# A change to a kernel

A Trainium2 kernel in raw Bass. Each change is traced through the code before it is run; then its result is given, and at the end why.

## The inputs

From the reference program:

~~~python
kernel_name = 'mk_decoder_postln_d4_seqx_r4_c4b520'
~~~

The reference program's inputs, by name, type and shape:

~~~text
x: float32 [8, 256, 256]
ctx_1024: float32 [8, 77, 256]
L0_attn_qkv_w: float32 [256, 768]
L0_attn_qkv_b: float32 [768]
L0_attn_w1_write: float32 [256, 64]
L0_attn_w2_write: float32 [256, 64]
L0_attn_w1_read: float32 [256, 64]
L0_attn_w2_read: float32 [256, 64]
L0_attn_kv_geo_w: float32 [256, 512]
L0_attn_out_w: float32 [256, 256]
L0_attn_out_b: float32 [256]
L0_attn_kv_gate: float32 []
L0_attn_mem_scale: float32 [16]
L0_attn_decay_logits: float32 [16]
L0_xattn_ln1_w: float32 [256]
L0_xattn_ln1_b: float32 [256]
L0_xattn_ln2_w: float32 [256]
L0_xattn_ln2_b: float32 [256]
L0_xattn_Wq: float32 [256, 1024]
L0_xattn_Wkv: float32 [256, 2048]
L0_xattn_Wo: float32 [1024, 256]
L0_ffn_router_w: float32 [256, 8]
L0_ffn_w1: float32 [8, 256, 256]
L0_ffn_w2: float32 [8, 256, 256]
L0_ffn_shared_gate_up: float32 [256, 512]
L0_ffn_shared_down: float32 [256, 256]
L0_ffn_shared_gate_w: float32 [256, 1]
L1_attn_Wq: float32 [256, 256]
L1_attn_bq: float32 [256]
L1_attn_Wk: float32 [256, 256]
L1_attn_bk: float32 [256]
L1_attn_Wv: float32 [256, 256]
L1_attn_bv: float32 [256]
L1_xattn_ln1_g: float32 [256]
L1_xattn_ln1_b: float32 [256]
L1_xattn_ln2_g: float32 [256]
L1_xattn_ln2_b: float32 [256]
L1_xattn_Wq: float32 [256, 1024]
L1_xattn_Wkv: float32 [256, 2048]
L1_xattn_Wo: float32 [1024, 256]
L1_ffn_expert_sel: float32 [16, 256]
L1_ffn_keys: float32 [16, 256, 64]
L1_ffn_values: float32 [16, 64, 256]
L1_ffn_route_scale: float32 [1]
L2_attn_Wq_w: float32 [256, 256]
L2_attn_Wq_b: float32 [256]
L2_attn_Wk_w: float32 [256, 256]
L2_attn_Wk_b: float32 [256]
L2_attn_Wv_w: float32 [256, 256]
L2_attn_Wv_b: float32 [256]
L2_attn_Wo_w: float32 [256, 256]
L2_attn_Wo_b: float32 [256]
L2_xattn_Wq: float32 [256, 256]
L2_xattn_bq: float32 [256]
L2_xattn_Wk: float32 [256, 256]
L2_xattn_bk: float32 [256]
L2_xattn_Wv: float32 [256, 256]
L2_xattn_bv: float32 [256]
L2_xattn_Wp: float32 [256, 256]
L2_xattn_bp: float32 [256]
L2_ffn_rhs: float32 [256, 256]
L3_attn_W_in: float32 [1024, 256]
L3_attn_b_in: float32 [1024]
L3_attn_W_gate: float32 [512, 256]
L3_attn_b_gate: float32 [512]
L3_attn_W_out: float32 [256, 512]
L3_attn_b_out: float32 [256]
L3_attn_A_log: float32 [512, 16]
L3_attn_B_mat: float32 [512, 16]
L3_attn_C_mat: float32 [512, 16]
L3_attn_D_vec: float32 [512]
L3_xattn_Wq: float32 [256, 256]
L3_xattn_bq: float32 [256]
L3_xattn_Wk: float32 [256, 256]
L3_xattn_bk: float32 [256]
L3_xattn_Wv: float32 [256, 256]
L3_xattn_bv: float32 [256]
L3_xattn_Wo: float32 [256, 256]
L3_xattn_bo: float32 [256]
L3_ffn_gate_w: float32 [256, 8]
L3_ffn_w1: float32 [8, 256, 1024]
L3_ffn_w2: float32 [8, 1024, 256]
~~~

## The kernel

This version passes the check below. Parts that the changes do not touch are left out, as marked.

~~~python
from contextlib import ExitStack
import numpy as np
import concourse.bass as bass
from concourse import mybir
F32 = mybir.dt.float32
BF16 = mybir.dt.bfloat16
I32 = mybir.dt.int32
U32 = mybir.dt.uint32
ALU = mybir.AluOpType
ACT = mybir.ActivationFunctionType
AX = mybir.AxisListType
P = 128
B = 8
T = 256
D = 256
C = D // P
TT = T // P
N = B * T
H = 16
HU = 4
HT = P // 16
LW = P // H
CTX = 77
EPS = 1e-5
MASKED = -1e30
BANK = 512
# ... lines 27 to 43 left out
def columns(parts):
    at, out = 0, {}
# ... lines 46 to 49 left out
CONST = columns([("ident", 128), ("causal", 128), ("causal_t", 128), ("block", 128), ("tri", 128), ("ones", 128),
# ... lines 51 to 55 left out
PACK = [
# ... lines 57 to 73 left out
def part(image, table, name, chunks=None):
    at, n = table[name]
    v = image[:, at:at + n]
    return v.rearrange("p (c n) -> p c n", c=chunks) if chunks else v
def tail_dve(nc, S, dve, meanwhile=None):
    for tt in range(TT):
        nc.vector.bn_stats(S.bst[:, tt, :], S.ysb[:, tt, :])
    dve.drain()
    for tt in range(TT):
        last = nc.vector.bn_aggr(S.mv[:, tt, :], S.bst[:, tt, :])
# ... lines 84 to 90 left out
    for tt in range(TT):
        last = nc.vector.tensor_scalar(S.yn[:, tt, :], S.ysb[:, tt, :], S.mv[:, tt, 0:1], S.rstd[:, tt:tt + 1],
                                       ALU.subtract, ALU.mult)
# ... lines 94 to 111 left out
        for tt in range(TT):
# ... lines 113 to 115 left out
def tail_act(nc, S, act, slot, b):
# ... lines 117 to 119 left out
    nc.scalar.activation(S.x_t[:, :, bass.ds(b * T, T)],
                         S.O[:, slot, :].rearrange("p (c t) -> p c t", c=C), ACT.Copy).then_inc(S.o_free[slot], 1)
def pool_residual(nc, S, pool, b, bias=None):
# ... lines 123 to 128 left out
        for tt in range(TT):
            last = nc.gpsimd.tensor_tensor(S.xres[:, tt, :], S.x_nat[:, bass.ds(b * TT + tt, 1), :].rearrange("p a d -> p (a d)"), bias, ALU.add)
        last.then_inc(S.xres_ready, 1)
def dve_output(nc, S, dve, slot, meanwhile=None):
# ... lines 133 to 136 left out
    nc.vector.tensor_tensor(S.ysb[:], S.O[:, slot, :].rearrange("p (t d) -> p t d", t=TT), S.xres[:], ALU.add)\
        .then_inc(S.o_free[slot], 1)
    dve.drain().then_inc(S.xres_free, 1)
    tail_dve(nc, S, dve, meanwhile)
def sync_x(nc, S, sp, b):
    sp.wait_ge(S.xc_free, 1)
    sp.sem_inc(S.xc_free, -1)
    sp.dma_start(S.xc[:, :, 1:1 + T], S.x_t[:, :, bass.ds(b * T, T)]).then_inc(S.xc_ready, 16)
def prefetch(nc, S, sp, k):
# ... lines 146 to 154 stand in the diff
            pe.sem_inc(S.pt_ready, -2)
            pe.wait_ge(S.o_free[o_slot(u - 1)], 1)
            pe.sem_inc(S.o_free[o_slot(u - 1)], -1)
            product(u - 1).then_inc(S.o_full, 1)
        if u < n_units:
            pe.wait_ge(S.p_ready, 1)
            pe.sem_inc(S.p_ready, -1)
            transposes(u, 0).then_inc(S.t_full, 1)
            transposes(u, 1).then_inc(S.t_full_act, 1)
        if u in beside:
            beside[u]()
def dve_maxima(S, dve, row_max, u):
    dve.wait_ge(S.s_full, 1)
    dve.sem_inc(S.s_full, -1)
    row_max(u).then_inc(S.max_ready, 1)
def dve_units(nc, S, dve, n_units, row_max, evacuate, normalise, beside):
    def norm(u):
        dve.wait_ge(S.o_full, 1)
        dve.sem_inc(S.o_full, -1)
        normalise(u)
    for u in range(n_units):
        if u + 1 < n_units:
            dve_maxima(S, dve, row_max, u + 1)
        if u >= 1:
            norm(u - 1)
        dve.wait_ge(S.t_full, 1)
        dve.sem_inc(S.t_full, -1)
        evacuate(u).then_inc(S.pt_ready, 1)
        if u in beside:
            beside[u]()
    norm(n_units - 1)
def act_exps(S, act, exps, u):
    act.wait_ge(S.max_ready, 1)
    act.sem_inc(S.max_ready, -1)
    exps(u).then_inc(S.p_ready, 1)
def act_units(nc, S, act, n_units, exps, evacuate, beside):
    for u in range(n_units):
        if u >= 1:
            act_exps(S, act, exps, u)
        act.wait_ge(S.t_full_act, 1)
        act.sem_inc(S.t_full_act, -1)
        evacuate(u).then_inc(S.pt_ready, 1)
        if u in beside:
            beside[u]()
def attention16(nc, S, k, scale, mask=None, cross=False, out=True, geometry=False):
    W, TB = S.arena[k % 2], PACK[k]
    units = [(qt, g) for qt in range(TT) for g in range(H // HU)]
    NU = len(units)
# ... lines 203 to 210 left out
    def o_slot(u):
        return (1 + u) % 2
    with ExitStack() as ctx:
        def sb(name, shape, dt=F32):
            return ctx.enter_context(nc.sbuf_tensor(f"{name}_{k}", shape, dt))
        q_t = sb("q_t", [P, C, T])
        k_own = sb("k_own", [P, C, HT, key_tiles * kn])
# ... lines 218 to 226 left out
        if geometry:
            lines = sb("lines", [P, TT, 2, 2, 192])
# ... lines 229 to 231 left out
            line_pad = sb("line_pad", [P, TT, 2, H, LW])
            kv = sb("kv", [P, TT, 2, H, DH16])
            geo = sb("geo", [P, TT, 2, H, DH16])
            inc2 = prob
            lines_own = k_own[:].rearrange("p c h n -> p (c h) n")
            lines_read = sb("lines_read", [P, T])
# ... lines 238 to 243 left out
        def _(sp):
            prefetch(nc, S, sp, k + 1)
            with sp.Fori(0, B) as b:
                sync_x(nc, S, sp, b)
                if cross:
                    sp.dma_start(cc[:], S.ctx_t[:, :, bass.ds(b * CTX, CTX)]).then_inc(S.xc_ready, 16)
            sp.wait_ge(S.xc_free, 1)
        @block.tensor
        def _(pe):
# ... lines 253 to 267 left out
            def scores(u):
                qt, g = units[u]
# ... lines 270 to 282 left out
            def transposes(u, half):
                qt, g = units[u]
# ... lines 285 to 297 left out
            def product(u):
                qt, g = units[u]
                keys = key_range(qt)
                if u == NU - 1:
                    pe.sem_inc(S.t_free[0], 1)
                    pe.sem_inc(S.t_free[1], 1)
                for t in range(4):
                    for i, key in enumerate(keys):
                        last = nc.tensor.matmul(S.O[:, o_slot(u), t * VA16:(t + 1) * VA16],
                                                prob_t[0:kn, u % 2, t // 2, i, t % 2, :], v[0:kn, key, g * HU + t, :],
# ... lines 308 to 315 stand in the diff
            def keys(t):
                if t == 0:
                    pe.wait_ge(S.r_free[1], 1)
                    pe.sem_inc(S.r_free[1], -1)
                wk = part(W, TB, "wk", C)
                for c in range(C):
                    last = nc.tensor.matmul(S.R[:, 1, t * BANK:t * BANK + key_tiles * kn], wk[:, c, t * P:(t + 1) * P], src[:, c, :],
                                            start=(c == 0), stop=(c == C - 1))
                last.then_inc(S.k_full if t == 0 else S.k_full_act, 1)
            def values():
                pe.wait_ge(S.t_free[0], 1)
                pe.sem_inc(S.t_free[0], -1)
                wv = part(W, TB, "wv", C)
                for i in range(key_tiles):
                    for c in range(C):
                        last = nc.tensor.matmul(S.T[0:kn, 0, i * D:(i + 1) * D], src[:, c, i * kn:(i + 1) * kn],
                                                wv[:, c, :], start=(c == 0), stop=(c == C - 1))
# ... lines 333 to 359 stand in the diff
                for rw, full in ((0, S.lt_full), (1, S.lr_full)):
# ... lines 361 to 377 stand in the diff
                    for at, t, m in heads_of(u):
                        last = nc.tensor.matmul(S.R[:, (1 + u) % 2, at], lines_read[:, qt * P:(qt + 1) * P],
                                                lines_own[:, g * HU + t:g * HU + t + m, 0:n], start=True, stop=True)
                    last.then_inc(S.inc_full, 1)
            def gated_keys_transposed():
                pe.wait_ge(S.k_nat_ready, 1)
                pe.sem_inc(S.k_nat_ready, -1)
                for c in range(C):
                    pe.wait_ge(S.t_free[c], 1)
                    pe.sem_inc(S.t_free[c], -1)
# ... lines 388 to 394 stand in the diff
                pe.sem_inc(S.t_free[1], -1)
                pe.sem_inc(S.t_free[0], 1)
                pe.sem_inc(S.t_free[1], 1)
            def first_scores():
# ... lines 399 to 402 left out
                if not geometry:
                    pe.wait_ge(S.k_sb, 1)
                    pe.sem_inc(S.k_sb, -1)
                scores(0).then_inc(S.s_full, 1)
                scores(1).then_inc(S.s_full, 1)
            def output(amid=None):
                pe.wait_ge(S.o_free[1], 1)
                pe.sem_inc(S.o_free[1], -1)
                if not out:
                    if amid:
                        amid()
                    return
                pe.wait_ge(S.o_free[0], 1)
                pe.sem_inc(S.o_free[0], -1)
                for qt in range(TT):
                    for c in range(C):
                        last = nc.tensor.transpose(S.O[:, 1, (qt * C + c) * P:(qt * C + c + 1) * P],
                                                   attn[:, qt, c * P:(c + 1) * P], S.ident)
                last.then_inc(S.at_full, 1)
                if amid:
                    amid()
                pe.wait_ge(S.o_free[1], 1)
                pe.sem_inc(S.o_free[1], -1)
                for qt in range(TT):
                    for c in range(C):
                        last = nc.tensor.matmul(S.O[:, 0, qt * D:(qt + 1) * D], attn_t[:, qt, c, :], wo[:, c, :],
# ... lines 429 to 443 stand in the diff
                values()
# ... lines 445 to 462 stand in the diff
        def _(act):
            act.wait_ge(S.weights_ready[k], 16)
            def exps(u):
                n = len(key_range(units[u][0])) * kn
                for t in range(HU):
                    last = nc.scalar.activation(prob[:, u % 2, t * n:(t + 1) * n], S.R[:, u % 2, t * n:(t + 1) * n], ACT.Exp,
                                                bias=neg_max[:, u % 2, t:t + 1])
                return last
            def evacuate(u):
                n = len(key_range(units[u][0]))
                return nc.scalar.activation(prob_t[0:kn, u % 2, 1, 0:n, :, :].rearrange("p i t q -> p (i t q)"),
                                            S.T[0:kn, 1, 0:2 * n * P], ACT.Copy)
            if geometry:
                nc.scalar.activation(log_decay[:], part(W, TB, "decay"), ACT.Exp, scale=-1.0).then_inc(S.setup_act, 1)
# ... lines 477 to 479 left out
                act.drain()
                for h in range(H):
# ... lines 482 to 508 stand in the diff
                    act.wait_ge(S.inc_free, 1)
                    act.sem_inc(S.inc_free, -1)
# ... lines 511 to 519 stand in the diff
                act.sem_inc(S.xc_free, 1)
                for h in range(HT):
                    nc.scalar.activation(k_own[:, 1, h, :], S.R[:, 1, BANK:BANK + key_tiles * kn], ACT.Identity,
                                         bias=bk_own[:, h:h + 1], scale=part(S.const, CONST, "head")[:, h:h + 1])
                act.drain().then_inc(S.k_sb, 1)
            def attention_transposed():
                if out:
                    act.wait_ge(S.at_full, 1)
                    act.sem_inc(S.at_full, -1)
# ... lines 529 to 550 stand in the diff
                    keys()
                    act_exps(S, act, exps, 0)
                    tail_act(nc, S, act, 1, b)
            act_units(nc, S, act, NU, exps, evacuate, {})
            attention_transposed()
            tail_act(nc, S, act, 1, B - 1)
            if geometry:
# ... lines 558 to 560 left out
        def _(dve):
# ... lines 562 to 564 left out
            def row_max(u):
# ... lines 566 to 569 left out
            def evacuate(u):
                n = len(key_range(units[u][0]))
                return nc.vector.tensor_copy(prob_t[0:kn, u % 2, 0, 0:n, :, :].rearrange("p i t q -> p (i t q)"), S.T[0:kn, 0, 0:2 * n * P])
            def normalise(u):
                qt, g = units[u]
# ... lines 575 to 577 left out
                nc.vector.tensor_tensor(attn[:, qt, g * HU * DH16:(g + 1) * HU * DH16].rearrange("p (t d) -> p t d", t=HU),
                                        o[:, :, 0:DH16], rec[:, u % 2, :].unsqueeze(2).to_broadcast([P, 4, DH16]), ALU.mult)\
                    .then_inc(S.o_free[o_slot(u)], 1)
            if geometry:
# ... lines 582 to 591 left out
                nc.vector.tensor_tensor(decay_w[:], decay_w[:],
                                        part(S.const, CONST, "past").unsqueeze(1).to_broadcast([P, H, T]), ALU.mult)
            dve.drain()
            def queries():
                dve.wait_ge(S.q_full, 1)
                dve.sem_inc(S.q_full, -1)
                for t in range(C):
# ... lines 599 to 604 stand in the diff
                dve.sem_inc(S.k_full, -1)
                nc.vector.scalar_tensor_tensor(
# ... lines 607 to 617 stand in the diff
                bv = part(W, TB, "bv").rearrange("p (h d) -> p h d", h=H)
                for i in range(key_tiles):
                    last = nc.vector.tensor_tensor(v[0:kn, i, :, 0:DH16],
# ... lines 621 to 634 stand in the diff
                    nc.vector.tensor_tensor(prods[:, tt, :, :, :].rearrange("p w a n -> p w (a n)"),
                                            lines[:, tt, :, 0, :], lines[:, tt, :, 1, :], ALU.mult)
                dve.drain()
                flat = line[:].rearrange("p t w h i -> p (t w) (h i)")
                both = prods[:].rearrange("p t w a n -> p (t w) a n")
                nc.vector.tensor_tensor(flat, both[:, :, 0, :], both[:, :, 1, :], ALU.subtract)
                dve.drain()
                nc.vector.tensor_tensor(both[:, :, 0, :], flat, flat, ALU.mult)
                dve.drain()
                nc.vector.tensor_reduce(norm2[:].rearrange("p t w h -> p (t w) h"),
                                        both[:, :, 0, :].rearrange("p a (h i) -> p a h i", i=6), AX.X, ALU.add)\
                    .then_inc(S.norm_sum, 1)
            def unit_lines():
# ... lines 648 to 652 left out
                dve.drain()
                for tt in range(TT):
                    for rw in range(2):
# ... lines 656 to 667 stand in the diff
                    dve.sem_inc(S.inc_ready, -1)
                    for t in range(HU):
                        h = g * HU + t
                        last = nc.vector.tensor_tensor_reduce(
                            inc2[:, u % 2, t * n:(t + 1) * n], inc2[:, u % 2, t * n:(t + 1) * n], decay_w[:, h, T - n:T], 1.0, 0.0,
                            ALU.mult, ALU.add, mem[:, qt, h:h + 1])
                    last.then_inc(S.inc_free, 1)
                dve.drain()
                nc.vector.tensor_tensor(mem[:], mem[:],
                                        part(W, TB, "mem_scale").unsqueeze(1).to_broadcast([P, TT, H]), ALU.mult)\
                    .then_inc(S.mem_ready, 1)
                dve.wait_ge(S.gate_exp, 1)
                dve.sem_inc(S.gate_exp, -1)
                nc.vector.tensor_scalar(mem[:], mem[:], 1.0, None, ALU.add)
                dve.drain()
                nc.vector.reciprocal(mem[:], mem[:])
                dve.drain()
                nc.vector.tensor_scalar(mem[:], mem[:], part(W, TB, "kv_gate"), None, ALU.mult)
                dve.drain()
                for a in range(2):
                    for tt in range(TT):
                        gate = mem[:, tt, :].unsqueeze(2).to_broadcast([P, H, DH16])
                        nc.vector.tensor_tensor(geo[:, tt, a, :, :], geo[:, tt, a, :, :], gate, ALU.mult)
                dve.drain()
                for tt in range(TT):
                    nc.vector.tensor_tensor(v[:, tt, :, 0:DH16], kv[:, tt, 1, :, :], geo[:, tt, 1, :, :], ALU.add)
                for tt in range(TT):
                    last = nc.vector.tensor_tensor(kv[:, tt, 0, :, :], kv[:, tt, 0, :, :], geo[:, tt, 0, :, :], ALU.add)
                last.then_inc(S.k_nat_ready, 1)
            def output(meanwhile=None):
                if out:
                    dve_output(nc, S, dve, 0, meanwhile)
                else:
                    dve.drain()
                    dve.wait_ge(S.xres_ready, 1)
                    dve.sem_inc(S.xres_ready, -1)
                    nc.vector.tensor_tensor(S.ysb[:], attn[:], S.xres[:], ALU.add)
                    dve.drain().then_inc(S.xres_free, 1)
# ... lines 706 to 728 stand in the diff
                else:
                    values()
                    keys()
                    output(first_maxima)
            dve_units(nc, S, dve, NU, row_max, evacuate, normalise, {})
            output()
        @block.gpsimd
        def _(pool):
            pool.wait_ge(S.weights_ready[k], 16)
            def roots():
                if geometry:
# ... lines 740 to 742 left out
                    nc.gpsimd.tensor_tensor(flat, flat, part(S.const, CONST, "half"), ALU.pow).then_inc(S.norm_root, 1)
# ... lines 744 to 753 left out
def perceiver(nc, S, k):
    W, TB = S.arena[k % 2], PACK[k]
    HP = H // 2
    units = [(qt, hp) for qt in range(TT) for hp in range(HP)]
    NU = len(units)
    LATENTS = 4
    KC = [(0, P, CTX), (1, P, CTX + P), (2, CTX, 0)]
    LC = [(t, min(P, B * CTX - t * P)) for t in range(-(-B * CTX // P))]
    def o_slot(u):
        return u % 2
    with ExitStack() as ctx:
        def sb(name, shape, dt=F32):
            return ctx.enter_context(nc.sbuf_tensor(f"{name}_{k}", shape, dt))
# ... lines 767 to 784 left out
        def _(sp):
# ... lines 786 to 788 left out
            with sp.Fori(0, B) as b:
                sp.wait_ge(S.ctx_nt_ready, 1)
                sp.sem_inc(S.ctx_nt_ready, -1)
                sp.dma_start(keys_in[:, :, 0:CTX], ctx_nt[:, :, bass.ds(b * CTX, CTX)]).then_inc(S.xc_ready, 16)
# ... lines 793 to 795 left out
        def _(pe):
# ... lines 797 to 806 left out
            def scores(u):
                qt, hp = units[u]
# ... lines 809 to 824 left out
            def product(u):
                qt, hp = units[u]
# ... lines 827 to 843 left out
            def queries(j):
                if j == 0:
                    pe.wait_ge(S.lat_t_ready, 1)
                    pe.sem_inc(S.lat_t_ready, -1)
                pe.wait_ge(S.r_free[j], 1)
                pe.sem_inc(S.r_free[j], -1)
                for i in range(4):
                    for c in range(C):
                        last = nc.tensor.matmul(S.R[:, j, i * T:(i + 1) * T], wq[:, c, (4 * j + i) * P:(4 * j + i + 1) * P],
                                                keys_in[:, c, CTX:XK], start=(c == 0), stop=(c == C - 1))
                last.then_inc(S.q_full, 1)
            def keys(first):
                if first == 0:
                    pe.wait_ge(S.xc_ready, 16)
                    pe.sem_inc(S.xc_ready, -16)
                for j in range(first, first + 2):
# ... lines 860 to 865 left out
                    last.then_inc(S.k_full, 1)
# ... lines 867 to 888 left out
            def output():
                pe.wait_ge(S.t_free[0], 1)
                pe.sem_inc(S.t_free[0], -1)
                pe.wait_ge(S.t_free[1], 1)
                pe.sem_inc(S.t_free[1], -1)
                pe.sem_inc(S.t_free[0], 1)
                pe.sem_inc(S.t_free[1], 1)
                for qt in range(TT):
                    for c in range(XI // P):
                        last = nc.tensor.matmul(S.O[:, 0, qt * D:(qt + 1) * D], attn_t[:, c, qt * P:(qt + 1) * P], wo[:, c, :],
                                                start=(c == 0), stop=(c == XI // P - 1))
                last.then_inc(S.y_full, 1)
# ... lines 901 to 909 left out
            beside = {LATENTS + 2: latents, NU - 2: lambda: queries(0), NU - 1: lambda: queries(1), NU: lambda: keys(0)}
# ... lines 911 to 930 left out
        def _(act):
# ... lines 932 to 939 left out
            def exps(u):
# ... lines 941 to 944 left out
            def evacuate(u):
# ... lines 946 to 985 left out
        def _(dve):
# ... lines 987 to 1007 left out
            def row_max(u):
# ... lines 1009 to 1011 left out
            def evacuate(u):
                nc.vector.tensor_copy(prob_t[:, u % 2, 0, 0:2, :].rearrange("p c q -> p (c q)"), S.T[:, 0, 0:2 * P])
                return nc.vector.tensor_copy(prob_t[0:CTX, u % 2, 0, 2, :], S.T[0:CTX, 0, 2 * P:3 * P])
            def normalise(u):
                qt, hp = units[u]
# ... lines 1017 to 1041 left out
            def queries(j):
                dve.wait_ge(S.q_full, 1)
                dve.sem_inc(S.q_full, -1)
                nc.vector.tensor_scalar(q_t[:, 4 * j:4 * j + 4, :].rearrange("p i t -> p (i t)"), S.R[:, j, :],
                                        XD ** -0.5, None, ALU.mult).then_inc(S.r_free[j], 1)
# ... lines 1047 to 1053 left out
            def output(b, meanwhile=None):
                dve.wait_ge(S.y_full, 1)
                dve.sem_inc(S.y_full, -1)
                nc.vector.tensor_tensor(S.ysb[:], S.O[:, 0, :].rearrange("p (t d) -> p t d", t=TT), x_of(b), ALU.add)\
                    .then_inc(S.o_free[0], 1)
                dve.drain()
                tail_dve(nc, S, dve, meanwhile)
# ... lines 1061 to 1090 left out
    for tt in range(B * TT):
# ... lines 1092 to 1097 left out
    for tt in range(NT):
        nc.vector.max(top[:, tt, :], prob[:, tt, :])
    dve.drain()
    for tt in range(NT):
# ... lines 1102 to 1117 left out
def moe_silu(nc, S, k):
    W, TB = S.arena[k % 2], PACK[k]
    E, FC, NT = 8, 2, B * TT
    with ExitStack() as ctx:
        def sb(name, shape, dt=F32):
            return ctx.enter_context(nc.sbuf_tensor(f"{name}_{k}", shape, dt))
# ... lines 1124 to 1281 left out
def moe_relu(nc, S, k):
    W, TB = S.arena[k % 2], PACK[k]
    E, EH, CHOSEN, NT = 16, 64, 4, B * TT
    HC = E * EH // P
    with ExitStack() as ctx:
        def sb(name, shape, dt=F32):
            return ctx.enter_context(nc.sbuf_tensor(f"{name}_{k}", shape, dt))
# ... lines 1289 to 1416 left out
def int8_product(nc, S, k):
    W, TB = S.arena[k % 2], PACK[k]
    with ExitStack() as ctx:
        def sb(name, shape, dt=F32):
            return ctx.enter_context(nc.sbuf_tensor(f"{name}_{k}", shape, dt))
# ... lines 1422 to 1510 left out
            def output(b, meanwhile=None):
                dve.wait_ge(S.y_full, 1)
                dve.sem_inc(S.y_full, -1)
                for tt in range(TT):
                    last = nc.vector.scalar_tensor_tensor(S.ysb[:, tt, :], S.O[:, 0, tt * D:(tt + 1) * D], row_scale[:, tt:tt + 1],
                                                          rhs_scale[:], ALU.mult, ALU.mult)
                last.then_inc(S.o_free[0], 1)
                dve.drain()
                nc.vector.tensor_tensor(S.ysb[:], S.ysb[:], S.x_nat[:, bass.ds(b * TT, TT), :], ALU.add)
                dve.drain()
                tail_dve(nc, S, dve, meanwhile)
# ... lines 1522 to 1536 left out
def selective_scan(nc, S, k):
    W, TB = S.arena[k % 2], PACK[k]
# ... lines 1539 to 1542 left out
    with ExitStack() as ctx:
        def sb(name, shape, dt=F32):
            return ctx.enter_context(nc.sbuf_tensor(f"{name}_{k}", shape, dt))
# ... lines 1546 to 1577 left out
        def _(pe):
            with pe.Fori(0, CT) as ct:
# ... lines 1580 to 1582 left out
                for name in ("wd", "wx", "wg"):
                    wp = part(w, SCAN, name, C)
                    for ch in range(NCH):
                        psum, slot, free = banks[j % 4]
# ... lines 1587 to 1620 left out
        def _(act):
            with act.Fori(0, CT) as ct:
# ... lines 1623 to 1628 left out
                for name, func in (("bd", ACT.Relu), ("bx", ACT.Identity), ("bg", ACT.Sigmoid)):
                    for ch in range(NCH):
                        psum, slot, free = banks[j % 4]
# ... lines 1632 to 1643 left out
                for n in range(NS):
                    act.wait_ge(S.decay_free, 1)
                    act.sem_inc(S.decay_free, -1)
                    nc.scalar.activation(decay[:, n % 2, :].rearrange("p (b t) -> p b t", b=B)[:, :, 1:T],
                                         delta[:].rearrange("p (b t) -> p b t", b=B)[:, :, 1:T], ACT.Exp,
                                         scale=neg_a[:, n:n + 1]).then_inc(S.decay_ready, 1)
# ... lines 1650 to 1708 left out
def moe_capacity(nc, S, k, out):
    W, TB = S.arena[k % 2], PACK[k]
# ... lines 1711 to 1717 left out
    with ExitStack() as ctx:
        def sb(name, shape, dt=F32):
            return ctx.enter_context(nc.sbuf_tensor(f"{name}_{k}", shape, dt))
# ... lines 1721 to 1735 left out
        to = sb("to", [P, NT], U32)
        back = sb("back", [P, NT], U32)
        gates = sb("gates", [P, NT])
# ... lines 1739 to 1856 left out
        def _(act):
# ... lines 1858 to 1866 left out
            def expert(e, s, last_one=False):
# ... lines 1868 to 1880 left out
                nc.scalar.activation(ye[0:n, s, 2, :], S.O[0:n, 1, 0:D], ACT.Copy).then_inc(S.o_free[1], 1)
# ... lines 1882 to 1898 left out
        def _(dve):
# ... lines 1900 to 1910 left out
            nc.vector.tensor_tensor(prob[:], logits, total[:].unsqueeze(2).to_broadcast([P, NT, E3]), ALU.subtract).then_inc(S.o_free[0], 1)
# ... lines 1912 to 1928 left out
            nc.vector.tensor_tensor(one_hot[:], iota[:, 0:E3].unsqueeze(1).to_broadcast([P, NT, E3]),
                                    index_f[:, :, 0:1].to_broadcast([P, NT, E3]), ALU.is_equal).then_inc(S.h_ready, 1)
# ... lines 1931 to 1996 left out
        def _(pool):
# ... lines 1998 to 2018 left out
            nc.gpsimd.tensor_tensor(rstd[:], rstd[:], part(S.const, CONST, "neg_half"), ALU.pow).then_inc(S.ln_rstd, 1)
class Shared:
    pass
def decoder(nc, dram, layers=range(12)):
    with ExitStack() as ctx:
        S = Shared()
        def sb(name, shape, dt=F32):
            return ctx.enter_context(nc.sbuf_tensor(name, shape, dt))
        def sem(name):
            return ctx.enter_context(nc.semaphore(name))
        def sems(name, n=2):
            return [sem(f"{name}{i}") for i in range(n)]
        S.s_full = sem("s_full")
        S.max_ready = sem("max_ready")
        S.p_ready = sem("p_ready")
        S.t_full = sem("t_full")
        S.t_full_act = sem("t_full_act")
        S.pt_ready = sem("pt_ready")
        S.o_full = sem("o_full")
        S.q_full = sem("q_full")
        S.k_full = sem("k_full")
        S.k_full_act = sem("k_full_act")
        S.v_full = sem("v_full")
        S.v_full_act = sem("v_full_act")
        S.h_full = sem("h_full")
        S.h_full_up = sem("h_full_up")
        S.y_full = sem("y_full")
        S.at_full = sem("at_full")
        S.yt_full = sem("yt_full")
        S.ln_stat = sem("ln_stat")
        S.ln_rstd = sem("ln_rstd")
        S.yn_ready_pe = sem("yn_ready_pe")
        S.yn_ready_pool = sem("yn_ready_pool")
        S.yn_free = sem("yn_free")
        S.xres_ready = sem("xres_ready")
        S.xres_free = sem("xres_free")
        S.xc_ready = sem("xc_ready")
        S.xc_free = sem("xc_free")
        S.setup_act = sem("setup_act")
# ... lines 2058 to 2063 stand in the diff
        S.k_nat_ready = sem("k_nat_ready")
        S.lr_full = sem("lr_full")
        S.lines_sb = sem("lines_sb")
        S.nat_geo = sem("nat_geo")
        S.inc_free = sem("inc_free")
        S.inc_ready = sem("inc_ready")
        S.mem_ready = sem("mem_ready")
        S.gate_exp = sem("gate_exp")
        S.norm_sum = sem("norm_sum")
        S.norm_root = sem("norm_root")
        S.ctx_ready = sem("ctx_ready")
        S.ctx_stat = sem("ctx_stat")
        S.ctx_rstd = sem("ctx_rstd")
        S.ctx_norm_ready = sem("ctx_norm_ready")
        S.ctx_nt_ready = sem("ctx_nt_ready")
        S.lat_ready = sem("lat_ready")
        S.lat_t_ready = sem("lat_t_ready")
        S.k_sb = sem("k_sb")
        S.hid_free = sem("hid_free")
        S.h_ready = sem("h_ready")
        S.sg_ready = sem("sg_ready")
        S.sh_ready = sem("sh_ready")
        S.scan_w = sem("scan_w")
        S.scan_w_pe = sem("scan_w_pe")
        S.scan_w_act = sem("scan_w_act")
        S.scan_w_pool = sem("scan_w_pool")
        S.scan_w_free = sem("scan_w_free")
        S.diag_ready = sem("diag_ready")
        S.state_ready = sem("state_ready")
        S.state_used = sem("state_used")
        S.xp_ready = sem("xp_ready")
        S.decay_ready = sem("decay_ready")
        S.decay_free = sem("decay_free")
        S.zeros_ready = sem("zeros_ready")
        S.slots_clear = sem("slots_clear")
        S.to_ready = sem("to_ready")
        S.to_free = sem("to_free")
        S.scattered = sem("scattered")
        S.dispatched = sem("dispatched")
        S.combined = sem("combined")
        S.gathered = sems("gathered", 4)
        S.ye_free = sem("ye_free")
        S.ye_ready = sem("ye_ready")
        S.out_stored = sem("out_stored")
        S.r_free = sems("r_free")
        S.t_free = sems("t_free")
        S.o_free = sems("o_free")
        S.ew_ready = sems("ew_ready")
        S.ew_free = sems("ew_free")
        S.xe_ready = sems("xe_ready")
        S.xe_free = sems("xe_free")
        S.ye_stored = sems("ye_stored")
        S.weights_ready = sems("weights_ready", len(PACK))
        loaded = ctx.enter_context(nc.semaphore("loaded"))
        set_up = ctx.enter_context(nc.semaphore("set_up"))
        S.x_nat = sb("x_nat", [P, B * TT, D])
        S.x_t = sb("x_t", [P, C, N])
        S.ctx_t = sb("ctx_t", [P, C, B * CTX])
        S.const = sb("const", [P, sum(n for _, n in CONST.values())])
        S.masks = sb("masks", [P, 2, P], BF16)
        ident_b = sb("ident_b", [P, P], BF16)
        S.arena = [sb(f"arena{i}", [P, W_COLS]) for i in range(2)]
        S.xc = sb("xc", [P, C, 1 + T])
        S.xres = sb("xres", [P, TT, D])
        S.ysb = sb("ysb", [P, TT, D])
        S.yn = sb("yn", [P, TT, D])
        S.bst = sb("bst", [P, TT, 6])
        S.mv = sb("mv", [P, TT, 2])
        S.rstd = sb("rstd", [P, TT])
        S.ident = part(S.const, CONST, "ident")
        S.ident_b = ident_b[:]
        S.R = ctx.enter_context(nc.psum_tensor("R", [P, 2, 2 * BANK], F32))
        S.T = ctx.enter_context(nc.psum_tensor("T", [P, 2, BANK], F32))
        S.O = ctx.enter_context(nc.psum_tensor("O", [P, 2, BANK], F32))
        S.packs = [dram[f"pack{i}"] for i in range(len(PACK))]
        S.ctx_dram, S.scan_dram, S.w1_dram, S.w2_dram = dram["ctx"], dram["scan"], dram["w1"], dram["w2"]
        S.xe_dram = nc.dram_tensor("slots_in", (E3 * CAP + N, D), F32, kind="Internal").ap()
        S.ye_dram = nc.dram_tensor("slots_out", (E3 * CAP + 1, D), F32, kind="Internal").ap()
        with nc.Block() as block:
            @block.sync
            def _(sp):
                sp.dma_start(S.const[:], dram["const"]).then_inc(loaded, 16)
# ... lines 2146 to 2152 left out
                sp.sem_inc(S.xc_free, 1)
# ... lines 2154 to 2157 left out
            def _(dve):
                nc.vector.memset(S.xc[:], 0.0).then_inc(set_up, 1)
# ... lines 2160 to 2186 left out
def pack_inputs(i):
# ... lines 2188 to 2196 left out
    def lines(w, order):
# ... lines 2198 to 2207 left out
    qkv, qkv_b, geo = np.asarray(i[a + "qkv_w"]), np.asarray(i[a + "qkv_b"]), np.asarray(i[a + "kv_geo_w"])
# ... lines 2209 to 2244 left out
    const = cat(np.eye(P), np.where(j <= p, 0, MASKED), np.where(p <= j, 0, MASKED), np.where(p // 64 == j // 64, 0, MASKED),
# ... lines 2246 to 2263 left out
~~~

## The check

Each version is built for the chip and then run in the instruction-level simulator with its race detector on. The run must end, and the outputs must be finite and agree with the reference within bounds. A version can fail by a data race, a semaphore race, a deadlock, NaN or inf, wrong values, a read of memory that it has not written, or a refusal by the build. The simulator fills memory that was never written with NaN and refuses most reads of bytes that still belong to an earlier tile.

## Change 1, to the kernel above

~~~diff
--- before.py
+++ after.py
@@ -146,9 +146,11 @@
     if k < len(PACK):
         n = sum(w for _, w in PACK[k].values())
         sp.dma_start(S.arena[k % 2][:, 0:n], S.packs[k]).then_inc(S.weights_ready[k], 16)
-def pe_units(nc, S, pe, n_units, scores, transposes, product, o_slot, beside):
+def pe_units(nc, S, pe, n_units, scores, transposes, product, o_slot, beside, before=()):
     for u in range(n_units + 1):
         if 1 <= u < n_units - 1:
+            if u + 1 in before:
+                before[u + 1]()
             scores(u + 1).then_inc(S.s_full, 1)
         if u >= 1:
             pe.wait_ge(S.pt_ready, 2)
@@ -308,8 +310,9 @@
                                                 start=(i == 0), stop=(i == len(keys) - 1))
                 return last
             def queries():
-                pe.wait_ge(S.xc_ready, 32 if cross else 16)
-                pe.sem_inc(S.xc_ready, -(32 if cross else 16))
+                if not geometry:
+                    pe.wait_ge(S.xc_ready, 32 if cross else 16)
+                    pe.sem_inc(S.xc_ready, -(32 if cross else 16))
                 pe.wait_ge(S.r_free[0], 1)
                 pe.sem_inc(S.r_free[0], -1)
                 transposed(S.R[:, 0, :], wq, S.xc[:, :, 1:1 + T]).then_inc(S.q_full, 1)
@@ -333,27 +336,38 @@
                 last.then_inc(S.v_full, 1)
             def coordinates(tt):
                 rd, wr1, wr2 = (part(W, TB, name, C) for name in ("read", "write1", "write2"))
-                slot = (1 + tt) % 2
-                pe.wait_ge(S.r_free[slot], 1)
-                pe.sem_inc(S.r_free[slot], -1)
+                if tt == 0:
+                    pe.wait_ge(S.xc_ready, 16)
+                    pe.sem_inc(S.xc_ready, -16)
+                pe.wait_ge(S.r_free[tt], 1)
+                pe.sem_inc(S.r_free[tt], -1)
                 now = S.xc[:, :, 1 + tt * P:1 + (tt + 1) * P]
                 before = S.xc[:, :, tt * P:(tt + 1) * P]
                 for x, w, at, n in ((before, wr1, 0, 192), (now, wr2, 192, 192), (now, rd, BANK, 384)):
                     for c in range(C):
-                        last = nc.tensor.matmul(S.R[:, slot, at:at + n], x[:, c, :], w[:, c, :],
+                        last = nc.tensor.matmul(S.R[:, tt, at:at + n], x[:, c, :], w[:, c, :],
                                                 start=(c == 0), stop=(c == C - 1))
                 last.then_inc(S.lines_full, 1)
-            def naturals():
+            def naturals(tt):
                 nat = part(W, TB, "nat", C)
-                for tt in range(TT):
-                    slot = (1 + tt) % 2
-                    pe.wait_ge(S.r_free[slot], 1)
-                    pe.sem_inc(S.r_free[slot], -1)
-                    for at in (0, BANK):
-                        for c in range(C):
-                            last = nc.tensor.matmul(S.R[:, slot, at:at + BANK], S.xc[:, c, 1 + tt * P:1 + (tt + 1) * P],
-                                                    nat[:, c, at:at + BANK], start=(c == 0), stop=(c == C - 1))
-                    last.then_inc(S.nat_full, 1)
+                pe.wait_ge(S.r_free[tt], 1)
+                pe.sem_inc(S.r_free[tt], -1)
+                for at, full in ((0, S.nat_full), (BANK, S.nat_full_act)):
+                    for c in range(C):
+                        last = nc.tensor.matmul(S.R[:, tt, at:at + BANK], S.xc[:, c, 1 + tt * P:1 + (tt + 1) * P],
+                                                nat[:, c, at:at + BANK], start=(c == 0), stop=(c == C - 1))
+                    last.then_inc(full, 1)
+            def naturals_used():
+                pe.wait_ge(S.nat_geo, 1)
+                pe.sem_inc(S.nat_geo, -1)
+            def within(u, work):
+                pe.sem_inc(S.r_free[u % 2], 1)
+                work()
+            def slot_back(u):
+                pe.wait_ge(S.r_free[u % 2], 1)
+                pe.sem_inc(S.r_free[u % 2], -1)
+                if u in (2, 3):
+                    naturals_used()
             def lines_transposed():
                 pe.wait_ge(S.line_ready, 1)
                 pe.sem_inc(S.line_ready, -1)
@@ -361,17 +375,19 @@
                     pe.wait_ge(S.t_free[rw], 1)
                     pe.sem_inc(S.t_free[rw], -1)
                     for tt in range(TT):
-                        last = nc.tensor.transpose(S.T[:, rw, tt * P:(tt + 1) * P],
-                                                   line_pad[:, tt, rw, :, :].rearrange("p h i -> p (h i)"), S.ident)
+                        for i in range(rw + 1):
+                            last = nc.tensor.transpose(S.T[:, rw, i * T + tt * P:i * T + (tt + 1) * P],
+                                                       line_pad[:, tt, rw - i, :, :].rearrange("p h i -> p (h i)"), S.ident)
                     last.then_inc(full, 1)
-            def incidences():
-                pe.wait_ge(S.t_free[0], 1)
-                pe.sem_inc(S.t_free[0], -1)
-                pe.wait_ge(S.t_free[1], 1)
-                pe.sem_inc(S.t_free[1], -1)
-                pe.sem_inc(S.t_free[0], 1)
-                pe.sem_inc(S.t_free[1], 1)
-                for u, (qt, g) in enumerate(units):
+            def incidences(first):
+                if first == 0:
+                    pe.wait_ge(S.t_free[0], 1)
+                    pe.sem_inc(S.t_free[0], -1)
+                    pe.wait_ge(S.t_free[1], 1)
+                    pe.sem_inc(S.t_free[1], -1)
+                    pe.sem_inc(S.t_free[0], 1)
+                    pe.sem_inc(S.t_free[1], 1)
+                for u, (qt, g) in list(enumerate(units))[first:first + NU // 2]:
                     n = (qt + 1) * P
                     pe.wait_ge(S.r_free[(1 + u) % 2], 1)
                     pe.sem_inc(S.r_free[(1 + u) % 2], -1)
@@ -388,7 +404,7 @@
                     for tt in range(TT):
                         last = nc.tensor.transpose(S.T[:, c, tt * P:(tt + 1) * P],
                                                    kv[:, tt, 0, c * HT:(c + 1) * HT, :].rearrange("p h i -> p (h i)"), S.ident)
-                    last.then_inc(S.k_full, 1)
+                    last.then_inc(S.k_full if c == 0 else S.k_full_act, 1)
                 pe.wait_ge(S.t_free[0], 1)
                 pe.sem_inc(S.t_free[0], -1)
                 pe.wait_ge(S.t_free[1], 1)
@@ -429,15 +445,22 @@
                                                 start=(c == 0), stop=(c == C - 1))
                 last.then_inc(S.y_full, 1)
             if geometry:
-                beside = {NU - 2: queries, NU - 1: lambda: coordinates(0), NU: lambda: (coordinates(1), naturals())}
+                beside = {0: lambda: within(0, lambda: coordinates(0)), 1: lambda: within(1, lambda: coordinates(1)),
+                          2: lambda: within(2, lambda: naturals(0)), 3: lambda: within(3, lambda: naturals(1)), NU - 2: queries}
+                before = {u + 2: lambda u=u: slot_back(u) for u in range(4)}
+                for tt in range(TT):
+                    coordinates(tt)
+                for tt in range(TT):
+                    naturals(tt)
+                for tt in range(TT):
+                    naturals_used()
                 queries()
-                coordinates(0)
-                coordinates(1)
-                naturals()
                 lines_transposed()
-                incidences()
+                incidences(0)
+                incidences(NU // 2)
                 gated_keys_transposed()
             else:
+                before = {}
                 beside = {NU - 2: queries, NU - 1: lambda: keys(0), NU: values}
                 queries()
                 keys(0)
@@ -445,18 +468,20 @@
                 keys(1)
             first_scores()
             with pe.Fori(0, B - 1):
-                pe_units(nc, S, pe, NU, scores, transposes, product, o_slot, beside)
+                pe_units(nc, S, pe, NU, scores, transposes, product, o_slot, beside, before)
+                if geometry:
+                    lines_transposed()
                 output(None if geometry else lambda: keys(1))
                 if geometry:
-                    lines_transposed()
+                    incidences(0)
                     tail_pe(nc, S, pe, 1)
-                    incidences()
+                    incidences(NU // 2)
                     gated_keys_transposed()
                     first_scores()
                 else:
                     first_scores()
                     tail_pe(nc, S, pe, 1)
-            pe_units(nc, S, pe, NU, scores, transposes, product, o_slot, {})
+            pe_units(nc, S, pe, NU, scores, transposes, product, o_slot, {}, {})
             output()
             tail_pe(nc, S, pe, 1)
         @block.scalar
@@ -482,27 +507,28 @@
                     last = nc.scalar.activation(decay_w[:, h, :], part(S.const, CONST, "steps"), ACT.Exp,
                                                 scale=log_decay[:, h:h + 1])
                 last.then_inc(S.setup_act, 1)
-            def coordinates_naturals():
-                for tt in range(TT):
-                    slot = (1 + tt) % 2
-                    act.wait_ge(S.lines_full, 1)
-                    act.sem_inc(S.lines_full, -1)
-                    nc.scalar.activation(lines[:, tt, :, :, :].rearrange("p w a n -> p w (a n)"),
-                                         S.R[:, slot, :].rearrange("p (w n) -> p w n", w=2)[:, :, 0:384], ACT.Copy)\
-                        .then_inc(S.r_free[slot], 1)
-                    act.drain().then_inc(S.lines_sb, 1)
-                for tt in range(TT):
-                    slot = (1 + tt) % 2
-                    act.wait_ge(S.nat_geo, 1)
-                    act.sem_inc(S.nat_geo, -1)
-                    nc.scalar.activation(geo[:, tt, :, :, :].rearrange("p a h d -> p (a h d)"),
-                                         S.R[:, slot, BANK:2 * BANK], ACT.Copy).then_inc(S.r_free[slot], 1)
+            def coordinates(tt):
+                act.wait_ge(S.lines_full, 1)
+                act.sem_inc(S.lines_full, -1)
+                nc.scalar.activation(lines[:, tt, :, :, :].rearrange("p w a n -> p w (a n)"),
+                                     S.R[:, tt, :].rearrange("p (w n) -> p w n", w=2)[:, :, 0:384], ACT.Copy)\
+                    .then_inc(S.r_free[tt], 1)
+                act.drain().then_inc(S.lines_sb, 1)
+            def naturals(tt):
+                act.wait_ge(S.nat_full_act, 1)
+                act.sem_inc(S.nat_full_act, -1)
+                nc.scalar.activation(geo[:, tt, :, :, :].rearrange("p a h d -> p (a h d)"),
+                                     S.R[:, tt, BANK:2 * BANK], ACT.Copy).then_inc(S.nat_geo, 1)
             def lines_transposed():
                 act.wait_ge(S.lr_full, 1)
                 act.sem_inc(S.lr_full, -1)
-                nc.scalar.activation(lines_read[:], S.T[:, 1, 0:T], ACT.Copy).then_inc(S.t_free[1], 1)
-            def incidences():
-                for u, (qt, g) in enumerate(units):
+                nc.scalar.activation(lines_read[:], S.T[:, 1, 0:T], ACT.Copy)
+                for h in range(HT, H):
+                    last = nc.scalar.activation(lines_own[:, h, :], S.T[:, 1, T:2 * T], ACT.Copy,
+                                                scale=part(S.const, CONST, "line_head")[:, h:h + 1])
+                last.then_inc(S.t_free[1], 1)
+            def incidences(first):
+                for u, (qt, g) in list(enumerate(units))[first:first + NU // 2]:
                     n = (qt + 1) * P
                     act.wait_ge(S.inc_full, 1)
                     act.sem_inc(S.inc_full, -1)
@@ -511,9 +537,16 @@
                     nc.scalar.activation(inc2[:, u % 2, 0:HU * n], S.R[:, (1 + u) % 2, 0:HU * n], ACT.Square)\
                         .then_inc(S.r_free[(1 + u) % 2], 1)
                     act.drain().then_inc(S.inc_ready, 1)
+            def gates():
                 act.wait_ge(S.mem_ready, 1)
                 act.sem_inc(S.mem_ready, -1)
                 nc.scalar.activation(mem[:], mem[:], ACT.Exp, scale=-1.0).then_inc(S.gate_exp, 1)
+                act.wait_ge(S.k_full_act, 1)
+                act.sem_inc(S.k_full_act, -1)
+                for h in range(HT):
+                    last = nc.scalar.activation(k_own[:, 1, h, :], S.T[:, 1, 0:T], ACT.Copy,
+                                                scale=part(S.const, CONST, "head")[:, h:h + 1])
+                last.then_inc(S.t_free[1], 1)
             def keys():
                 act.wait_ge(S.k_full_act, 1)
                 act.sem_inc(S.k_full_act, -1)
@@ -529,22 +562,31 @@
                     nc.scalar.activation(attn_t[:].rearrange("p q c t -> p (q c t)"), S.O[:, 1, :], ACT.Copy)\
                         .then_inc(S.o_free[1], 1)
             if geometry:
-                coordinates_naturals()
+                for tt in range(TT):
+                    coordinates(tt)
+                for tt in range(TT):
+                    naturals(tt)
                 lines_transposed()
-                incidences()
+                incidences(0)
+                incidences(NU // 2)
+                gates()
             else:
                 act.wait_ge(S.setup_dve, 1)
                 act.sem_inc(S.setup_dve, -1)
                 keys()
             act_exps(S, act, exps, 0)
+            beside = {}
+            if geometry:
+                beside = {0: lambda: coordinates(0), 1: lambda: coordinates(1), 2: lambda: naturals(0), 3: lambda: naturals(1)}
             with act.Fori(0, B - 1) as b:
-                act_units(nc, S, act, NU, exps, evacuate, {})
+                act_units(nc, S, act, NU, exps, evacuate, beside)
                 if geometry:
-                    coordinates_naturals()
+                    lines_transposed()
                     attention_transposed()
-                    lines_transposed()
+                    incidences(0)
                     tail_act(nc, S, act, 1, b)
-                    incidences()
+                    incidences(NU // 2)
+                    gates()
                     act_exps(S, act, exps, 0)
                 else:
                     attention_transposed()
@@ -599,6 +641,8 @@
                     last = nc.vector.tensor_scalar(q_t[:, t, :], S.R[:, 0, t * T:(t + 1) * T], bq[:, t:t + 1], scale,
                                                    ALU.add, ALU.mult)
                 last.then_inc(S.r_free[0], 1)
+                if geometry:
+                    dve.sem_inc(S.xc_free, 1)
             own = part(S.const, CONST, "head").unsqueeze(2).to_broadcast([P, HT, key_tiles * kn])
             def keys():
                 dve.wait_ge(S.k_full, 1)
@@ -607,11 +651,10 @@
                     k_own[:, 0, :, :], S.R[:, 1, 0:key_tiles * kn].unsqueeze(1).to_broadcast([P, HT, key_tiles * kn]),
                     part(W, TB, "bk")[:, 0:1], own, ALU.add, ALU.mult).then_inc(S.r_free[1], 1)
             def gated_keys():
-                for c in range(C):
-                    dve.wait_ge(S.k_full, 1)
-                    dve.sem_inc(S.k_full, -1)
-                    nc.vector.tensor_tensor(k_own[:, c, :, :], S.T[:, c, 0:T].unsqueeze(1).to_broadcast([P, HT, T]), own, ALU.mult)\
-                        .then_inc(S.t_free[c], 1)
+                dve.wait_ge(S.k_full, 1)
+                dve.sem_inc(S.k_full, -1)
+                nc.vector.tensor_tensor(k_own[:, 0, :, :], S.T[:, 0, 0:T].unsqueeze(1).to_broadcast([P, HT, T]), own, ALU.mult)\
+                    .then_inc(S.t_free[0], 1)
             def values():
                 dve.wait_ge(S.v_full, 1)
                 dve.sem_inc(S.v_full, -1)
@@ -621,14 +664,12 @@
                                                    S.T[0:kn, 0, i * D:(i + 1) * D].rearrange("p (h d) -> p h d", h=H),
                                                    bv[0:kn], ALU.add)
                 last.then_inc(S.t_free[0], 1)
-            def naturals():
-                for tt in range(TT):
-                    slot = (1 + tt) % 2
-                    dve.wait_ge(S.nat_full, 1)
-                    dve.sem_inc(S.nat_full, -1)
-                    nc.vector.tensor_tensor(kv[:, tt, :, :, :].rearrange("p a h d -> p (a h d)"), S.R[:, slot, 0:BANK],
-                                            part(W, TB, "nat_b"), ALU.add).then_inc(S.nat_geo, 1)
-                dve.sem_inc(S.xc_free, 1)
+            def naturals(tt):
+                dve.wait_ge(S.nat_full, 1)
+                dve.sem_inc(S.nat_full, -1)
+                nc.vector.tensor_tensor(kv[:, tt, :, :, :].rearrange("p a h d -> p (a h d)"), S.R[:, tt, 0:BANK],
+                                        part(W, TB, "nat_b"), ALU.add).then_inc(S.r_free[tt], 1)
+            def line_norms():
                 dve.wait_ge(S.lines_sb, 2)
                 dve.sem_inc(S.lines_sb, -2)
                 for tt in range(TT):
@@ -656,12 +697,13 @@
                         last = nc.vector.tensor_tensor(line_pad[:, tt, rw, :, 0:6], line[:, tt, rw, :, :],
                                                        norm2[:, tt, rw, :].unsqueeze(2).to_broadcast([P, H, 6]), ALU.mult)
                 last.then_inc(S.line_ready, 1)
-            def gates():
+            def lines_to_heads():
                 dve.wait_ge(S.lt_full, 1)
                 dve.sem_inc(S.lt_full, -1)
-                nc.vector.tensor_tensor(lines_own, S.T[:, 0, 0:T].unsqueeze(1).to_broadcast([P, H, T]),
-                                        part(S.const, CONST, "line_head").unsqueeze(2).to_broadcast([P, H, T]), ALU.mult)\
+                nc.vector.tensor_tensor(lines_own[:, 0:HT, :], S.T[:, 0, 0:T].unsqueeze(1).to_broadcast([P, HT, T]),
+                                        part(S.const, CONST, "line_head")[:, 0:HT].unsqueeze(2).to_broadcast([P, HT, T]), ALU.mult)\
                     .then_inc(S.t_free[0], 1)
+            def gates():
                 for u, (qt, g) in enumerate(units):
                     n = (qt + 1) * P
                     dve.wait_ge(S.inc_ready, 1)
@@ -706,23 +748,29 @@
                     tail_dve(nc, S, dve, meanwhile)
             def first_maxima():
                 dve_maxima(S, dve, row_max, 0)
-            queries()
             if geometry:
-                naturals()
+                for tt in range(TT):
+                    naturals(tt)
+                queries()
+                line_norms()
                 unit_lines()
+                lines_to_heads()
                 gates()
                 gated_keys()
+                beside = {2: lambda: naturals(0), 3: lambda: naturals(1), 4: line_norms, NU - 2: queries, NU - 1: unit_lines}
             else:
+                beside = {NU - 2: queries}
+                queries()
                 nc.vector.tensor_scalar(bk_own[:], part(S.const, CONST, "head"), part(W, TB, "bk")[:, 1:2], None, ALU.mult)\
                     .then_inc(S.setup_dve, 1)
                 keys()
                 values()
             first_maxima()
             with dve.Fori(0, B - 1):
-                dve_units(nc, S, dve, NU, row_max, evacuate, normalise, {NU - 2: queries})
+                dve_units(nc, S, dve, NU, row_max, evacuate, normalise, beside)
                 if geometry:
-                    naturals()
-                    output(unit_lines)
+                    lines_to_heads()
+                    output()
                     gates()
                     gated_keys()
                     first_maxima()
@@ -2058,6 +2106,7 @@
         S.setup_dve = sem("setup_dve")
         S.lines_full = sem("lines_full")
         S.nat_full = sem("nat_full")
+        S.nat_full_act = sem("nat_full_act")
         S.line_ready = sem("line_ready")
         S.lt_full = sem("lt_full")
         S.inc_full = sem("inc_full")
~~~

### Trace

**Step 1. The hunks.**
- `pe_units` gains `before`, called ahead of `scores(u + 1)`.
- PE `queries` skips the `xc_ready` wait under geometry. `coordinates(0)` takes it instead.
- PE `coordinates` and `naturals` use `S.R[:, tt]`. `nat_full_act` is new. `naturals_used`, `within` and `slot_back` use `nat_geo` and `r_free`.
- PE `lines_transposed` writes T bank 1 columns 0:512. `incidences` is split in halves. The second gated key transpose signals `k_full_act`.
- The PE schedule moves coordinates and naturals into units 0 to 3, and transposes lines before `output`.
- ACT: `coordinates(tt)` and `naturals(tt)`, heads 8:16 of `lines_own`, and `k_own[:, 1]` in a new `gates`.
- DVE: `xc_free` moves to `queries`. `gated_keys` keeps half 0, `lines_to_heads` writes heads 0:8, and `line_norms` and `unit_lines` move into units 4 and 7.
- One semaphore is added.

**Step 2. Prologue on R.** `coordinates(0)` takes `r_free[0]` and fills slot 0. ACT copies it and returns the credit. `coordinates(1)` does the same on slot 1. `naturals(0)` writes R0 bank 0 with `nat_full`, then bank 1 with `nat_full_act`. DVE reads bank 0 and returns `r_free[0]`, while ACT reads bank 1 and raises only `nat_geo`.

Could later PE work overwrite bank 1 while ACT still reads it? Both `naturals_used()` calls come first, each consuming one `nat_geo`, so both ACT reads are finished. The two readers sit in different banks, so no collision arises.

**Step 3. Borrowing R inside the units (NU = 8).** `first_scores` fills slots 0 and 1.
- u=0: PE waits `p_ready` (exps(0) done, hence row_max(0) done) and transposes. `within(0, …)` adds `r_free[0]` = 1, and `coordinates(0)` takes it to 0 and writes slot 0. ACT's `beside[0]` reads it and returns 1.
- u=1: `before[2]` is `slot_back(0)`, which takes the credit before `scores(2)` writes slot 0. Later `within(1, …)` uses slot 1 after exps(1).
- u=2: `slot_back(1)`, `scores(3)`, then `naturals(0)` in slot 0 after exps(2).
- u=3: `slot_back(2)` waits `r_free[0]` from DVE and `nat_geo` from ACT, then `scores(4)`; `naturals(1)` uses slot 1.
- u=4: `slot_back(3)`, then `scores(5)`.
- u=5 and u=6: no key 6 or 7 in `before`, so the old course applies.

The lambda binds `u=u`, so the slots are right. The PE increment and the later ACT or DVE increment on one `r_free` are separated by the matmul and its `full` semaphore, so no wait can be met by the wrong one. That `r_free` is zero on entering the units rests on lines 399 to 402, which are left out; likewise the line that returns the credits near NU-2.

**Step 4. Do the engines block each other in those units?** ACT at u=0 evacuates T before `coordinates(0)`, and PE issues the coordinates before `slot_back(0)`. DVE at u=3 asks for `s_full` of unit 4, which needs its own `naturals(0)`, already done at its u=2. At u=4 it needs `naturals(1)`, done at u=3. ACT naturals run at u=2 and 3 after evacuation, before exps of the next unit. No cycle.

**Step 5. xc.** PE reads xc in coordinates, naturals and last in queries. DVE's `dve.sem_inc(S.xc_free, 1)` follows its `q_full` wait, which PE raises after all three, since matmuls complete in program order by the Trainium skill (TensorE: Matmul & The Clock Gate). Counts: one prologue plus seven trips gives 8 releases and 8 takes of `xc_ready`. Geometry is not cross, so `coordinates` takes 16. The next DMA reads another batch's columns of `x_t` than `tail_act(b)` writes.

**Step 6. lines, geo, kv rewritten early.** Old readers of `lines` are DVE's `line_norms`, ordered before `line_ready`, then PE, then the next `lines_full`. `geo` and `kv` were last read before `k_nat_ready` or by PE's gated transposes, and the next `nat_full` comes later on PE. DVE now waits only for half 0 of those transposes, but the rewrite of `kv` waits on `nat_full`, a later PE product, which closes it. DVE `gates` reads `geo` only after `inc_ready`, raised by an ACT drain after `naturals`.

**Step 7. lines_own aliasing k_own.** ACT writes heads 8:16, that is `k_own[:, 1]`, after `lr_full`. PE raises that after the last `scores`, so no reader remains. For rw=1 the inner loop puts `line_pad[…, 1]` at 0:256 and `line_pad[…, 0]` at 256:512, exactly one 2 KiB bank. ACT reads `T:2 * T` for the write lines and `0:T` for `lines_read`, which agrees with the old rw meaning. Incidences(0) waits both `t_free`, so both halves are in place.

For gated keys, each engine overwrites its half only after a transpose that PE issued after all incidences. PE then waits both `t_free` before `first_scores`. `t_free[1]` rides on the last ACT copy, and the ACT queue is strict FIFO. The operands are fp32 PSUM reads with a `[P, 1]` scale, a form the Trainium skill allows (ScalarE: Activation LUTs).

**Step 8. Tail schedule.** PE: lines_transposed, output, incidences(0), tail_pe, incidences(4). T credits: product(7) gives 1 each, lines_transposed takes them, and DVE `lines_to_heads` (before DVE enters `output`) and ACT return them. ACT: lines_transposed, attention_transposed, incidences(0), tail_act. PE's unit 3 needs ACT's evacuation of unit 1. ACT's later units need `inc_free` from DVE `gates`, after DVE's own output. DVE output needs `y_full`, which PE issued earlier. A cycle would need `tail_dve` to wait on this trip's `tail_pe`; lines 84 to 115 are partly hidden, and the printed part shows none.

**Step 9. Norms and Pool.** `line_norms` at u=4 takes `lines_sb` 2, both raised at ACT units 0 and 1. `unit_lines` at u=7 needs `norm_root` from Pool. If Pool's loop served the layer norm ahead of `roots()`, this would hang, because `ln_stat` now comes after `unit_lines`. The order is in lines 744 to 753, left out. The old code also signalled `norm_sum` before `ln_stat`, which suits roots first. The allocation of `prods` is likewise not printed, so an alias with `prob` cannot be excluded or shown.

**Step 10. inc2 = prob.** ACT incidence writes follow `lr_full`, after PE's last prob transposes. exps(0) follows `mem_ready` and the final maxima. Ordered.

**Step 11. Other layers.** `before=()` serves the perceiver; the else branches set `before = {}` and DVE's `beside`, with `queries()` still first. The final units take `{}`, so nothing is borrowed without return. The semaphore `nat_full_act` is created before use.

**Step 12. Weighing.** No printed line yields a fault. The riskiest new access is naturals into R slots during the units, read by two engines; `slot_back` with `naturals_used()` closes it. The remaining doubt is Pool's hidden order, which would be a hang. The forecast is that the version passes.

Verdict before the run: it passes the check (chance of passing: 82 in 100).

### Result

The version passed the check.

## Why change 1 passed

A near version failed with a data race:

~~~text
RaceCondition: Single-core race (core 0)
READ(xc) without proper synchronization with prior op WRITE(xc) that updates xc_ready to 16, but this READ only waited on xc_ready >= 0. The prior op is SDMA packets on HWDGE queue of SP (qSPDynamicHW) engines 0,1,2,3,4,5,6,7,8,9,10,11,12,13,14,15 (#6 on engine 0).
Prior Instruction I-105 :  SP DMACopy out=[dt.float32@xc_set+1:[[514, 128], [257, 2], [1, 256]]] in=[dt.float32@x_t_set:R[SP_tmp_103][[4096, 128], [2048, 2], [1, 256]]] queue=qSPDynamicHW mode=Copy oob_is_err=True cce_op=AluOpType.bypass single_packet=False ant_dge_precooked=False  update:S[xc_ready]+=16
[cut]
~~~

From that version to this one:

~~~diff
--- before.py
+++ after.py
@@ -311,6 +311,7 @@
                 return last
             def queries():
-                pe.wait_ge(S.xc_ready, 32 if cross else 16)
-                pe.sem_inc(S.xc_ready, -(32 if cross else 16))
+                if not geometry:
+                    pe.wait_ge(S.xc_ready, 32 if cross else 16)
+                    pe.sem_inc(S.xc_ready, -(32 if cross else 16))
                 pe.wait_ge(S.r_free[0], 1)
                 pe.sem_inc(S.r_free[0], -1)
@@ -336,4 +337,7 @@
             def coordinates(tt):
                 rd, wr1, wr2 = (part(W, TB, name, C) for name in ("read", "write1", "write2"))
+                if tt == 0:
+                    pe.wait_ge(S.xc_ready, 16)
+                    pe.sem_inc(S.xc_ready, -16)
                 pe.wait_ge(S.r_free[tt], 1)
                 pe.sem_inc(S.r_free[tt], -1)
~~~

The change moves PE's first read of `S.xc` in each batch. The prologue now runs `coordinates(tt)` and `naturals(tt)` before `queries()`, and the loop runs `coordinates(0)` beside unit 0 and `queries` only at `NU - 2`. The wait for the load therefore has to move with that first read. It does: under `if tt == 0:`, `coordinates` does `pe.wait_ge(S.xc_ready, 16)` and takes 16 back before its first matmul, and `queries` skips its own wait under geometry.

The near version kept the wait in `queries`. Its message says a read of `xc` "only waited on xc_ready >= 0" against I-105, the SP DMA that raises `xc_ready` by 16. The printed part of the message does not name the reader; it is likely a matmul of `coordinates`, the first PE work to read the tile.

The deciding rule is in the message and in the Trainium skill (DMA: Bandwidth & Descriptors): only the full increment of 16 shows that the data has landed. On a chip the near version could feed old or partly loaded columns to PE; that was not run. The opposite edge holds too: `dve.sem_inc(S.xc_free, 1)` follows the `q_full` wait, and `queries` is PE's last reader in the batch.

The trace in hindsight. The forecast was right. Step 5 comes nearest to the deciding place. Recounted, it holds: one prologue and seven trips give 8 takes and 8 releases of xc. It argues the release and the balance well, but never asks what stands before the first read. Step 1's "`coordinates(0)` takes it instead" and Step 5's "`coordinates` takes 16" name the new wait, but neither checks that it stands before the first read, so the risk that the near version met was not tested. Step 3 (the `r_free` credits), Step 8 (`tail_dve`) and Step 9 (Pool order, `prods`) rested on left-out lines. For the simulator, the pass settles that Pool's order does not hang and that no race there was reported.

To carry over. When a change puts a new first reader of a DMA-loaded tile ahead of the old one, check that the wait on the load's full count of 16 moved to that reader, and that the release still follows the new last reader.
